# A change to a kernel

A Trainium2 kernel in raw Bass. Each change is traced through the code before it is run; then its result is given, and at the end why.

## The inputs

From the reference program:

~~~python
kernel_name = 'mk_gnn_ffn_d1_gnn_r8_880d69'
~~~

The reference program's inputs, by name, type and shape:

~~~text
x: float32 [1250, 512]
src: int32 [20000]
dst: int32 [20000]
L0_gnn_W1: float32 [512, 512]
L0_gnn_b1: float32 [512]
L0_gnn_W2: float32 [512, 512]
L0_gnn_b2: float32 [512]
L0_ffn_router_w: float32 [8, 512]
L0_ffn_router_b: float32 [8]
L0_ffn_fc1_w: float32 [8, 2048, 512]
L0_ffn_fc1_b: float32 [8, 2048]
L0_ffn_fc2_w: float32 [8, 512, 1024]
L0_ffn_fc2_b: float32 [8, 512]
~~~

## The kernel

This version passes the check below. Parts that the changes do not touch are left out, as marked.

~~~python
from contextlib import ExitStack
import concourse.bass as bass
from concourse import mybir
F32 = mybir.dt.float32
F32R = mybir.dt.float32r
BF16 = mybir.dt.bfloat16
FP8 = mybir.dt.float8e4
FP16 = mybir.dt.float16
I32 = mybir.dt.int32
ALU = mybir.AluOpType
ACT = mybir.ActivationFunctionType
AX = mybir.AxisListType
P = 128
N = 1250
D = 512
EDGES = 20000
NT = -(-N // P)
NP = NT * P
TAIL = N - (NT - 1) * P
EG = 4
GE = -(-EDGES // (EG * P))
ET = EG * GE
KD = D // P
EX = 8
TOP = 2
HID = 1024
CH = 6
PARTS_AT = (1, 3, 4, 6, 7, 8, 9)
ACT_CHUNKS = (1, 3, 2, 4, 5)
CW = KD * D
MAXT = (TOP * N + (P - 1) * EX + EX) // P
META = 4
ROW = D + META
EPS = 1e-5
NO_NODE = 4095
def build(nc, x, src, dst, W1, b1, W2, b2, rw, rb, wall, fc1b, fc2b, out):
    rows_dram = nc.dram_tensor("expert_rows", ((MAXT + 1) * P, ROW), F32).ap()
    with ExitStack() as ctx:
        def sb(name, shape, dt, c=ctx):
            return c.enter_context(nc.sbuf_tensor(name, shape, dt))
        def sem(name):
            return ctx.enter_context(nc.semaphore(name))
        ps = ctx.enter_context(nc.psum_tensor("ps", [P, 8, 512], F32))
        ident = sb("ident", [P, P], F32)
        xres = sb("xres", [P, NT, D], F32)
        gstart = sb("gstart", [1, EX + 1], I32)
        with nc.sbuf_tensor("raw", [P, CH, CW], F32) as raw:
            pass
        raw_in = [sem(f"raw_in{c}") for c in range(CH)]
        scattered = sem("scattered")
        out_stored = sem("out_stored")
        graph_block(nc, ctx, locals())
        expert_block(nc, ctx, locals())
def graph_block(nc, outer, env):
    x, src, dst, W1, b1, W2, b2, rw, rb, wall, fc2b, out = (env[k] for k in (
        "x", "src", "dst", "W1", "b1", "W2", "b2", "rw", "rb", "wall", "fc2b", "out"))
    ident, xres, raw, gstart, ps = (env[k] for k in ("ident", "xres", "raw", "gstart", "ps"))
    raw_in, scattered, out_stored, rows_dram = (env[k] for k in ("raw_in", "scattered", "out_stored", "rows_dram"))
    with ExitStack() as ctx:
        def sb(name, shape, dt):
            return ctx.enter_context(nc.sbuf_tensor(name, shape, dt))
        def sem(name):
            return ctx.enter_context(nc.semaphore(name))
        with (nc.sbuf_tensor("hot_d", [P, ET, P], BF16) as hot_d,
              nc.sbuf_tensor("flags", [P, NT * ET], BF16) as flags):
            pass
        with (nc.sbuf_tensor("hhi", [P, NT, D], F32R) as hhi,
              nc.sbuf_tensor("hlo", [P, NT, D], F32R) as hlo,
              nc.sbuf_tensor("dis_bc", [P, NP], F32) as dis_bc):
# ... lines 70 to 72 left out
        with nc.sbuf_tensor("CTx", [P, NT, NP], F32) as CTx:
            pass
        CT = sb("CT", [P, NT, NP], F32R)
        CTlo = sb("CTlo", [P, NT, NP], FP8)
        h = sb("h", [P, NT, D], F32)
        with (nc.sbuf_tensor("hot_s", [P, EG, NP], BF16) as hot_s,
              nc.sbuf_tensor("eyez", [P, 2 * NP], BF16) as eyez,
              nc.sbuf_tensor("iota", [P, NP], FP16) as iota,
              nc.sbuf_tensor("src_i", [P, ET], I32) as src_i,
              nc.sbuf_tensor("dst_i", [P, ET], I32) as dst_i):
            pass
        with nc.sbuf_tensor("ranges_row", [1, 2 * NP], F32) as spare:
            pass
        with nc.sbuf_tensor("h1T", [P, KD, NP], F32) as h1T:
            pass
        rows = sb("rows", [P, NT, ROW], F32)
        xn1 = rows[:, :, 0:D]
        blank = sb("blank", [P, ROW], F32)
        wts = sb("wts", [P, TOP, NT], F32)
        slots = sb("slots", [P, TOP, NT], I32)
        token = sb("token", [P, NT], F32)
        Wg = sb("Wg", [P, KD, D], F32)
        xn = sb("xn", [P, 2, D], F32)
        xnT = sb("xnT", [P, 2, KD, P], F32)
        b2_bc = sb("b2_bc", [P, D], F32)
# ... lines 98 to 113 left out
        t4 = sb("t4", [P, 4, NT], F32)
        ones_b = sb("ones_b", [P, P], BF16)
        ones_f = sb("ones_f", [P, P], F32)
        below = sb("below", [P, P], BF16)
        lg = sb("lg", [P, NT, EX], F32)
        valid = sb("valid", [P, NT], F32)
        iota_e = sb("iota_e", [P, NT, EX], F32)
        sc8 = sb("sc8", [P, 2, NT, EX], F32)
        top = sb("top", [P, TOP, NT, EX], F32)
        mx = sb("mx", [P, 6, NT], F32)
# ... lines 124 to 138 left out
        zero_out = sem("zero_out")
        pool_made = sem("pool_made")
# ... lines 141 to 146 left out
        xn_made = sem("xn_made")
# ... lines 148 to 174 left out
        lg_ps = sem("lg_ps")
        mem_made = sem("mem_made")
        rank_ps = sem("rank_ps")
        slots_made = sem("slots_made")
        cw_made = sem("cw_made")
        cwT_ps = sem("cwT_ps")
        cwT_made = sem("cwT_made")
        eb_ps = sem("eb_ps")
        GROUPS = [(0, 512), (512, 1024), (1024, NP)]
        bank = lambda i: ps[:, i, :]
# ... lines 185 to 187 left out
        def _(sp):
            sp.dma_start(dst_i[:, :], dst).then_inc(edges_in, 16)
            sp.dma_start(src_i[:, :], src).then_inc(edges_in, 16)
            xt = x[0:(NT - 1) * P, :].rearrange("(t p) d -> p t d", p=P)
            for i in range(3):
                sp.dma_start(xres[:, 3 * i:3 * i + 3, :], xt[:, 3 * i:3 * i + 3, :]).then_inc(x_in[i], 16)
            sp.dma_start(Wg[:, :, :], W1.rearrange("(k p) n -> p k n", p=P)).then_inc(w1_in, 16)
            sp.wait_ge(pool_made, 1)
            sp.dma_start(xres[0:TAIL, NT - 1, :], x[(NT - 1) * P:N, :]).then_inc(x_in[3], 16)
            sp.dma_start(b1c[:, :], b1).then_inc(consts_in, 16)
            sp.dma_start(rwT[:, :, :], rw.rearrange("(k p) e -> p k e", p=P)).then_inc(consts_in, 16)
            sp.dma_start(rb_bc[:, :], rb.partition_broadcast(P)).then_inc(consts_in, 16)
            sp.dma_start(b2_bc[:, :], b2.partition_broadcast(P)).then_inc(consts_in, 16)
            sp.wait_ge(pool_made, 18)
            for g in range(MAXT + 1):
                sp.dma_start(rows_dram[g * P:(g + 1) * P, :], blank[:, :]).then_inc(zero_out, 16)
            sp.dma_start(out[N:N + P, :], blank[:, 0:D]).then_inc(out_stored, 16)
            sp.wait_ge(h_ps, NT)
            sp.dma_start(Wg[:, :, :], W2.rearrange("(k p) n -> p k n", p=P)).then_inc(w2_in, 16)
            sp.wait_ge(hhi_made, NT)
            sp.wait_ge(hlo_made, NT)
            sp.dma_start(fc2b_sb, fc2b).then_inc(fc2b_in, 16)
            sp.wait_ge(agg2_ps, NT)
            for c in range(CH):
                sp.dma_start(raw[:, c, :], wall[c, :, :]).then_inc(raw_in[c], 16)
            for t in range(NT):
                n = P if t < NT - 1 else TAIL
                sp.wait_ge(agg2_out, NT + t + 1)
                sp.dma_start(out[t * P:t * P + n, :], xres[0:n, t, :]).then_inc(out_stored, 16)
        @block.gpsimd
        def _(pool):
            made = 0
            def step(ins):
                nonlocal made
                made += 1
                ins.then_inc(pool_made, 1)
                pool.wait_ge(pool_made, made)
            step(pool.memset(xres[:, NT - 1, :], 0.0))
            step(pool.memset(eyez[:, :], 0.0))
            mid = eyez[:, NP - P:NP]
            step(pool.affine_select(out=mid, in_=mid, compare_op=ALU.not_equal, fill=1.0, base=0,
                                    pattern=[[-1, P]], channel_multiplier=1))
            step(pool.memset(ident[:, :], 0.0))
            step(pool.affine_select(out=ident[:, :], in_=ident[:, :], compare_op=ALU.not_equal, fill=1.0,
                                    base=0, pattern=[[-1, P]], channel_multiplier=1))
            step(pool.memset(ones_b[:, :], 1.0))
            step(pool.iota(iota[:, :], pattern=[[1, NP]], base=1, channel_multiplier=0,
                           allow_small_or_imprecise_dtypes=True))
            step(pool.iota(spare[0:1, 0:GE], pattern=[[1, GE]], base=1, channel_multiplier=0,
                           allow_small_or_imprecise_dtypes=True))
            step(pool.iota(spare[0:1, GE:2 * GE], pattern=[[-1, GE]], base=GE, channel_multiplier=0,
                           allow_small_or_imprecise_dtypes=True))
            step(pool.memset(ones_f[:, :], 1.0))
            step(pool.affine_select(out=below[:, :], in_=ones_b[:, :], compare_op=ALU.is_gt, fill=0.0,
                                    base=0, pattern=[[1, P]], channel_multiplier=-1))
            step(pool.memset(valid[:, :], 1.0))
            step(pool.affine_select(out=valid[:, :], in_=valid[:, :], compare_op=ALU.is_gt, fill=0.0,
                                    base=N, pattern=[[-P, NT]], channel_multiplier=-1))
            step(pool.iota(iota_e[:, :, :], pattern=[[0, NT], [1, EX]], base=-EX, channel_multiplier=0,
                           allow_small_or_imprecise_dtypes=True))
            step(pool.iota(thr[:, :, :], pattern=[[0, EX], [P, NT]], base=0, channel_multiplier=0,
                           allow_small_or_imprecise_dtypes=True))
            step(pool.memset(blank[:, :], 0.0))
            step(pool.iota(blank[:, D:D + 1], pattern=[[0, 1]], base=N, channel_multiplier=1,
                           allow_small_or_imprecise_dtypes=True))
            step(pool.iota(token[:, :], pattern=[[P, NT]], base=0, channel_multiplier=1,
                           allow_small_or_imprecise_dtypes=True))
            for n in range(3 * NT):
                b, q = n // 3, n % 3
                m = min(4, NT - 4 * q)
                pool.wait_ge(ct_copied, n + 1)
                pool.wait_ge(ct_made, n + 1)
                pool.tensor_tensor(CTlo[:, 4 * q:4 * q + m, b * P:(b + 1) * P],
                                   xn[:, n % 2, 0:m * P].rearrange("p (k n) -> p k n", k=m),
                                   CT[:, 4 * q:4 * q + m, b * P:(b + 1) * P], ALU.subtract, saturate=False)\
                    .then_inc(ctlo_made, 1)
            pool.wait_ge(zero_out, 16 * (MAXT + 1))
            pool.wait_ge(slots_made, 1)
            for t in range(NT):
                n = P if t < NT - 1 else TAIL
                for k in range(TOP):
                    pool.indirect_dma_start(
                        rows_dram, bass.IndirectOffsetOnAxis(slots[0:n, k, t:t + 1], 0),
                        rows[0:n, t, :], None).then_inc(scattered, 16)
            pool.wait_ge(scattered, 16 * NT * TOP)
        @block.tensor
        def _(pe):
            pe.wait_ge(flags_made, 1)
# ... lines 276 to 280 left out
            def either(large, products):
                with pe.If(large != 0):
                    pe.wait_ge(whole_made, NT)
                    products(CTx, lambda part: part.bitcast(F32))
                with pe.Else():
                    products(CT, lambda part: part)
            def transposes(t, of, to):
                for k in range(KD):
                    tr = pe.transpose(to[:, k * P:(k + 1) * P], of[:, k * P:(k + 1) * P], ident[:, :])
                return tr
# ... lines 291 to 422 left out
            for t in range(NT):
                mm = pe.matmul(bank(5)[:, 0:EX], ones_b[:, :], mem_b[:, t, :], start=(t == 0),
                               stop=(t == NT - 1))
            mm.then_inc(rank_ps, 1)
            pe.wait_ge(fc2b_in, 16)
            pe.wait_ge(cw_made, 1)
            for t in range(NT + 2):
                if t < NT:
# ... lines 431 to 442 left out
            def root(n, to, of):
                act.wait_ge(var_made, n)
                act.activation(to, of, ACT.Sqrt).then_inc(root_made, 1)
# ... lines 446 to 513 left out
        def _(v):
            done = 0
            def link(ins):
                nonlocal done
                done += 1
                ins.then_inc(dve, 1)
                v.wait_ge(dve, done)
# ... lines 521 to 535 left out
            def stats(t):
                link(v.bn_stats(stat[:, :], xres[:, t, :]))
                link(v.bn_aggr(mv[:, t, :], stat[:, :]))
            def hot_d_part(i):
                a, b = ET * i // len(PARTS_AT), ET * (i + 1) // len(PARTS_AT)
                v.tensor_tensor(hot_d[:, a:b, :], iota[:, 0:P].unsqueeze(1).to_broadcast([P, b - a, P]),
                                dst_f[:, a:b].unsqueeze(2).to_broadcast([P, b - a, P]), ALU.is_equal)\
                 .then_inc(hot_d_made, 1)
# ... lines 544 to 547 left out
            def groups_used():
                v.wait_ge(flags_summed, 1)
                v.wait_ge(pool_made, 9)
                link(v.tensor_reduce(used, flat[0:1, 0:NT * ET].rearrange("p (b i j) -> p b i j", j=EG, b=NT),
                                     AX.X, ALU.max))
# ... lines 553 to 624 left out
            for t in range(NT):
                v.wait_ge(hhi_made, t + 1)
                v.scalar_tensor_tensor(hlo[:, t, :], h[:, t, :], dis[:, t:t + 1], hhi[:, t, :],
                                       ALU.mult, ALU.subtract).then_inc(hlo_made, 1)
            v.wait_ge(disbc_made, 1)
            n = 0
            for lo, hi in GROUPS:
                for j in range(KD):
                    v.wait_ge(agg1_ps, n + 1)
# ... lines 634 to 646 left out
            for m in range(NT):
# ... lines 648 to 657 left out
                v.tensor_scalar(xn1[:, m, :], xres[:, m, :], mv[:, m, 0:1], rs[:, m:m + 1],
                                ALU.subtract, ALU.mult).then_inc(xn_made, 1)
            v.wait_ge(lg_ps, NT)
            v.wait_ge(pool_made, 18)
            bc = lambda a: a.unsqueeze(2).to_broadcast([P, NT, EX])
            link(v.tensor_tensor(lg[:, :, :], bank(1)[:, 0:NT * EX].rearrange("p (t e) -> p t e", t=NT),
                                 rb_bc[:, :].unsqueeze(1).to_broadcast([P, NT, EX]), ALU.add))
            for k in range(TOP):
# ... lines 666 to 668 left out
                link(v.tensor_reduce(mx[:, 4, :], sc8[:, 1, :, :], AX.X, ALU.min))
                link(v.tensor_tensor(top[:, k, :, :], iota_e[:, :, :], bc(mx[:, 4, :]), ALU.is_equal))
                if k == 0:
                    v.tensor_scalar(rows[:, :, D + 1], mx[:, 4, :], 0.0, None, ALU.add)
                    link(v.scalar_tensor_tensor(lg[:, :, :], top[:, 0, :, :], -3.0e38, lg[:, :, :],
                                                ALU.mult, ALU.add))
            v.tensor_tensor(mx[:, 2, :], mx[:, 1, :], mx[:, 0, :], ALU.subtract).then_inc(var_made, 1)
            link(v.tensor_tensor(sc8[:, 0, :, :], top[:, 0, :, :], top[:, 1, :, :], ALU.add))
            v.tensor_tensor(mem_b[:, :, :], sc8[:, 0, :, :], bc(valid[:, :]), ALU.mult).then_inc(mem_made, 1)
            v.wait_ge(var_made, 6 + NT)
            v.wait_ge(root_made, 6 + NT)
            link(v.tensor_scalar(mx[:, 4, :], mx[:, 3, :], 1.0, None, ALU.add))
            link(v.reciprocal(wts[:, 0, :], mx[:, 4, :]))
            link(v.tensor_tensor(wts[:, 1, :], wts[:, 0, :], mx[:, 3, :], ALU.mult))
            v.tensor_scalar(rows[:, :, D], token[:, :], 0.0, None, ALU.add)
            v.tensor_scalar(rows[:, :, D + 2], wts[:, 0, :], 0.0, None, ALU.add)
            v.tensor_scalar(rows[:, :, D + 3], wts[:, 1, :], 0.0, None, ALU.add)
            v.wait_ge(rank_ps, 1)
            link(v.tensor_scalar(e8[:, 0, :], bank(5)[:, 0:EX], 1.0, None, ALU.max))
            link(v.tensor_tensor(cmp8[:, :, :], e8[:, 0, :].unsqueeze(2).to_broadcast([P, EX, NT]),
# ... lines 689 to 701 left out
            for k in range(TOP):
                link(v.tensor_tensor(sc8[:, 0, :, :], top[:, k, :, :], rank[:, :, :], ALU.mult))
                link(v.tensor_reduce(mx[:, 4, :], sc8[:, 0, :, :], AX.X, ALU.add))
                link(v.tensor_scalar(slots[:, k, :], mx[:, 4, :], 0.0, None, ALU.add))
            v.sem_inc(slots_made, 1)
            link(v.tensor_tensor(sc8[:, 0, :, :], top[:, 0, :, :], bc(wts[:, 0, :]), ALU.mult))
            link(v.tensor_tensor(sc8[:, 1, :, :], top[:, 1, :, :], bc(wts[:, 1, :]), ALU.mult))
            v.tensor_tensor(sc8[:, 0, :, :], sc8[:, 0, :, :], sc8[:, 1, :, :], ALU.add).then_inc(cw_made, 1)
            for t in range(NT):
                v.wait_ge(eb_ps, t + 1)
                v.tensor_tensor(xres[:, t, :], xres[:, t, :], bank((3, 4, 0)[t % 3]), ALU.add).then_inc(agg2_out, 1)
def expert_block(nc, outer, env):
    wall, fc1b, out = env["wall"], env["fc1b"], env["out"]
    ident, raw, gstart, ps = (env[k] for k in ("ident", "raw", "gstart", "ps"))
    raw_in, out_stored, rows_dram = env["raw_in"], env["out_stored"], env["rows_dram"]
    with ExitStack() as ctx:
        def sb(name, shape, dt):
            return ctx.enter_context(nc.sbuf_tensor(name, shape, dt))
        def sem(name):
            return ctx.enter_context(nc.semaphore(name))
        sb("raw_place2", [P, CH, CW], F32)
        whi = sb("whi", [P, CH, KD, D], F32R)
        wlo = sb("wlo", [P, CH, KD, D], F32R)
        bias = sb("bias", [P, 2, 2, D], F32)
        xg = sb("xg", [P, ROW], F32)
        meta = sb("meta", [P, META], F32)
        expert = sb("expert", [P, 1], F32)
        gated = sb("gated", [P, TOP], F32)
        row_w = sb("row_w", [P, 1], F32)
        row_i = sb("row_i", [P, 1], I32)
        xhi = sb("xhi", [P, KD, P], F32R)
# ... lines 733 to 745 left out
        x_loaded = sem("x_loaded")
        xT_ps = sem("xT_ps")
# ... lines 748 to 758 left out
        y_out = sem("y_out")
        y_added = sem("y_added")
        rows_set = sem("rows_set")
        expert_set = sem("expert_set")
        meta_used = sem("meta_used")
        meta_kept = sem("meta_kept")
        tick = sem("tick")
        XT, Y = 6, 7
        bank = lambda i: ps[:, i, :]
        chunk = lambda w, c: w[:, c, :, :].rearrange("p k n -> p (k n)")
        x_tiles = rows_dram.rearrange("(g p) d -> g p d", p=P)
        def hi_ready(eng, e, c):
            if c == 0:
                eng.wait_ge(hi_dve, e + 1)
            else:
                eng.wait_ge(hi_act, (CH - 1) * e + ACT_CHUNKS.index(c) + 1)
        def lo_ready(eng, e, c):
            if c < 3:
                eng.wait_ge(lo_dve, 3 * e + c + 1)
            else:
                eng.wait_ge(lo_pool, 3 * e + c - 2)
        def tiles(eng, e):
            first = eng.value_load(gstart[0:1, bass.ds(e, 1)], min_val=0, max_val=MAXT - 1)
            last = eng.value_load(gstart[0:1, bass.ds(e + 1, 1)], min_val=1, max_val=MAXT)
            return first, last
        block = ctx.enter_context(nc.Block())
        @block.sync
        def _(sp):
            def load_bias(e):
                sp.dma_start(bias[:, :, :, :].rearrange("p q g n -> p (q g n)"),
                             fc1b[bass.ds(e, 1), :].rearrange("a n -> (a n)").partition_broadcast(P))\
                  .then_inc(bias_in, 16)
            load_bias(0)
            with sp.Fori(0, EX - 1) as e:
                for c in range(CH):
                    hi_ready(sp, e, c)
                    sp.sem_inc(tick, 1)
                    lo_ready(sp, e, c)
                    sp.sem_inc(tick, 1)
                    sp.dma_start(raw[:, c, :], wall[bass.ds(e * CH + CH + c, 1), :, :]
                                 .rearrange("a p n -> (a p) n")).then_inc(raw_in[c], 16)
                sp.wait_ge(bias_free, e + 1)
                load_bias(e + 1)
        @block.gpsimd
        def _(pool):
            def add_y():
                pool.indirect_dma_start(out, bass.IndirectOffsetOnAxis(row_i[:, :], 0), ysb[:, :], None,
                                        compute_op=ALU.add).then_inc(y_added, 16)
            pool.iota(row_i[:, :], pattern=[[0, 1]], base=N, channel_multiplier=1)
            pool.memset(row_w[:, :], 0.0).then_inc(rows_set, 1)
            pool.wait_ge(rows_set, 1)
            pool.dma_start(ysb[0:1, :], rows_dram[0:1, 0:D]).then_inc(y_added, 16)
            pool.wait_ge(out_stored, 16 * (NT + 1))
            with pool.Fori(0, EX) as e:
                for c in (3, 4, 5):
                    hi_ready(pool, e, c)
                    pool.tensor_tensor(chunk(wlo, c), raw[:, c, :], chunk(whi, c), ALU.subtract)\
                        .then_inc(lo_pool, 1)
                first, last = tiles(pool, e)
                with pool.Fori(first, last) as g:
                    pool.wait_ge(y_out, g + 1)
                    pool.wait_ge(y_added, 16 * g + 16)
                    pool.sem_inc(tick, 1)
                    pool.wait_ge(meta_kept, g + 1)
                    pool.sem_inc(tick, 1)
                    add_y()
            total = pool.value_load(gstart[0:1, EX:EX + 1], min_val=1, max_val=MAXT)
            pool.wait_ge(y_out, total + 1)
            pool.wait_ge(y_added, 16 * total + 16)
            pool.sem_inc(tick, 1)
            pool.wait_ge(meta_kept, total + 1)
            pool.sem_inc(tick, 1)
            add_y()
            pool.wait_ge(y_added, 16 * total + 32)
            pool.sem_inc(tick, 1)
        @block.tensor
        def _(pe):
            def transposes(to, of):
                for k in range(KD):
                    tr = pe.transpose(to[:, k * P:(k + 1) * P], of[:, k * P:(k + 1) * P], ident[:, :])
                return tr
            pe.wait_ge(x_loaded, 16)
            transposes(bank(Y), xg).then_inc(y_ps, 1)
            transposes(bank(XT), xg).then_inc(xT_ps, 1)
            pe.sem_inc(fc1_ps, 1)
            def product(o, hi, lo, c, e=None, part=(0, 3 * KD), start=True, stop=True):
                steps = [(k, l, w) for l, w in ((hi, whi), (lo, whi), (hi, wlo)) for k in range(KD)]
                for n in range(*part):
                    if n == 0:
                        hi_ready(pe, e, c)
                    if n == 2 * KD:
                        lo_ready(pe, e, c)
                    k, l, w = steps[n]
                    mm = pe.matmul(o, l[:, k, :], w[:, c, k, :], start=start and n == 0,
                                   stop=stop and n == len(steps) - 1)
                return mm
            with pe.Fori(0, EX) as e:
                first, last = tiles(pe, e)
                with pe.Fori(first, last) as g:
                    def turn(q):
                        pe.wait_ge(a_made, 2 * g + q + 1)
                        transposes(bank(4 + q), a[:, q, :]).then_inc(aT_ps, 1)
                    pe.wait_ge(xhi_made, g + 1)
                    product(bank(0), xhi, xlo, 0, e, (0, KD), stop=False)
                    pe.wait_ge(xlo_made, g + 1)
                    product(bank(0), xhi, xlo, 0, e, (KD, 3 * KD)).then_inc(fc1_ps, 1)
                    for c in (1, 2):
                        product(bank(c), xhi, xlo, c, e).then_inc(fc1_ps, 1)
                    product(bank(3), xhi, xlo, 3, e, (0, KD), stop=False)
                    turn(0)
                    product(bank(3), xhi, xlo, 3, e, (KD, 3 * KD)).then_inc(fc1_ps, 1)
                    pe.wait_ge(ahi_made, 2 * g + 1)
                    pe.wait_ge(alo_made, 2 * g + 1)
                    pe.wait_ge(y_out, g + 1)
                    product(bank(Y), ahi[:, 0, :, :], alo[:, 0, :, :], 4, e, (0, 7), stop=False)
                    turn(1)
                    product(bank(Y), ahi[:, 0, :, :], alo[:, 0, :, :], 4, e, (7, 3 * KD), stop=False)
                    pe.wait_ge(x_loaded, 16 * g + 32)
                    transposes(bank(XT), xg).then_inc(xT_ps, 1)
                    pe.wait_ge(ahi_made, 2 * g + 2)
                    product(bank(Y), ahi[:, 1, :, :], alo[:, 1, :, :], 5, e, (0, KD), start=False, stop=False)
                    pe.wait_ge(alo_made, 2 * g + 2)
                    product(bank(Y), ahi[:, 1, :, :], alo[:, 1, :, :], 5, e, (KD, 3 * KD), start=False)\
                        .then_inc(y_ps, 1)
        @block.scalar
        def _(act):
            def load_x(g):
                act.wait_ge(meta_kept, g)
                act.dma_start(xg[:, :], x_tiles[bass.ds(g, 1), :, :].rearrange("a p d -> (a p) d"))\
                   .then_inc(x_loaded, 16)
            def weigh_y(g):
                act.wait_ge(y_added, 16 * g + 16)
                act.wait_ge(meta_kept, g + 1)
                act.wait_ge(y_ps, g + 1)
                act.activation(ysb[:, :], bank(Y), ACT.Copy, scale=row_w[:, :]).then_inc(y_out, 1)
            def copy_x(n):
                act.wait_ge(xT_ps, n)
                act.activation(xhi[:, :, :].rearrange("p k n -> p (k n)"), bank(XT), ACT.Copy)\
                   .then_inc(xhi_made, 1)
            act.dma_start(xg[:, :], x_tiles[0, :, :]).then_inc(x_loaded, 16)
            copy_x(1)
            act.wait_ge(rows_set, 1)
            act.preload_act_table(ACT.Silu)
            with act.Fori(0, EX) as e:
                for c in ACT_CHUNKS:
                    if c == 4:
                        first, last = tiles(act, e)
                        act.wait_ge(y_ps, first + 1)
                    act.wait_ge(raw_in[c], 16 * e + 16)
                    act.activation(chunk(whi, c), raw[:, c, :], ACT.Copy).then_inc(hi_act, 1)
                with act.Fori(first, last) as g:
                    act.wait_ge(xT_ps, g + 1)
                    load_x(g + 1)
                    weigh_y(g)
                    for q in range(2):
                        act.wait_ge(t1_made, 2 * g + q + 1)
                        act.activation(sl[:, q, :], t1[:, q, :], ACT.Silu).then_inc(sl_made, 1)
                        act.wait_ge(aT_ps, 2 * g + q + 1)
                        act.activation(ahi[:, q, :, :].rearrange("p k n -> p (k n)"), bank(4 + q), ACT.Copy)\
                           .then_inc(ahi_made, 1)
                    copy_x(g + 2)
            total = act.value_load(gstart[0:1, EX:EX + 1], min_val=1, max_val=MAXT)
            weigh_y(total)
        @block.vector
        def _(v):
            def lower_x(n):
                v.wait_ge(xhi_made, n)
                v.tensor_tensor(xlo[:, :, :].rearrange("p k n -> p (k n)"), bank(XT),
                                xhi[:, :, :].rearrange("p k n -> p (k n)"), ALU.subtract).then_inc(xlo_made, 1)
            def keep_meta():
                v.tensor_copy(meta[:, :], xg[:, D:ROW]).then_inc(meta_kept, 1)
            v.memset(expert[:, :], float(-EX)).then_inc(expert_set, 1)
            v.wait_ge(expert_set, 1)
            v.wait_ge(x_loaded, 16)
            keep_meta()
            lower_x(1)
            with v.Fori(0, EX) as e:
                v.wait_ge(raw_in[0], 16 * e + 16)
                v.tensor_copy(chunk(whi, 0), raw[:, 0, :]).then_inc(hi_dve, 1)
                for c in range(3):
                    if c == 2:
                        v.wait_ge(bias_in, 16 * e + 16)
                    hi_ready(v, e, c)
                    v.tensor_tensor(chunk(wlo, c), raw[:, c, :], chunk(whi, c), ALU.subtract).then_inc(lo_dve, 1)
                first, last = tiles(v, e)
                with v.Fori(first, last) as g:
                    def gate(q):
                        v.wait_ge(fc1_ps, 4 * g + 2 * q + 2)
                        v.tensor_tensor(t1[:, q, :], bank(2 * q), bias[:, q, 0, :], ALU.add).then_inc(t1_made, 1)
                    def up(q):
                        v.wait_ge(fc1_ps, 4 * g + 2 * q + 3)
                        v.tensor_tensor(a[:, q, :], bank(2 * q + 1), bias[:, q, 1, :], ALU.add)\
                         .then_inc(u_made, 1)
                        v.wait_ge(u_made, 2 * g + q + 1)
                        v.wait_ge(sl_made, 2 * g + q + 1)
                        v.tensor_tensor(a[:, q, :], a[:, q, :], sl[:, q, :], ALU.mult).then_inc(a_made, 1)
                    def lower_a(q):
                        v.wait_ge(ahi_made, 2 * g + q + 1)
                        v.tensor_tensor(alo[:, q, :, :].rearrange("p k n -> p (k n)"), bank(4 + q),
                                        ahi[:, q, :, :].rearrange("p k n -> p (k n)"), ALU.subtract)\
                         .then_inc(alo_made, 1)
                    gate(0)
                    up(0)
                    gate(1)
                    lower_a(0)
                    up(1)
                    lower_a(1)
                    lower_x(g + 2)
                    v.wait_ge(y_added, 16 * g + 32)
                    v.tensor_scalar(row_i[:, :], meta[:, 0:1], 0.0, None, ALU.add).then_inc(meta_used, 1)
                    v.scalar_tensor_tensor(gated[:, 0:1], meta[:, 1:2], expert[:, :], meta[:, 2:3],
                                           ALU.is_equal, ALU.mult).then_inc(meta_used, 1)
                    v.scalar_tensor_tensor(gated[:, 1:2], meta[:, 1:2], expert[:, :], meta[:, 3:4],
                                           ALU.not_equal, ALU.mult).then_inc(meta_used, 1)
                    v.wait_ge(meta_used, 3 * g + 3)
                    v.tensor_tensor(row_w[:, :], gated[:, 0:1], gated[:, 1:2], ALU.add)
                    keep_meta()
                v.sem_inc(bias_free, 1)
                v.tensor_scalar(expert[:, :], expert[:, :], 1.0, None, ALU.add).then_inc(expert_set, 1)
                v.wait_ge(expert_set, e + 2)
def kernel(**inputs):
    import numpy as np
    import concourse.bacc as bacc
    from concourse.bass_utils import run_bass_kernel_spmd
    arr = {k: np.asarray(v) for k, v in inputs.items()}
    def edges(a, pad):
        whole = np.full(ET * P, pad, np.int32)
        whole[:EDGES] = a
        return np.ascontiguousarray(whole.reshape(ET, P).T)
    fc1 = arr["L0_ffn_fc1_w"].reshape(EX, 2, 2, D, KD, P).transpose(0, 2, 1, 5, 4, 3).reshape(EX, 4, P, CW)
    fc2 = arr["L0_ffn_fc2_w"].reshape(EX, D, 2, KD, P).transpose(0, 2, 4, 3, 1).reshape(EX, 2, P, CW)
    arrays = {
        "x": arr["x"],
        "src": edges(arr["src"], 0),
        "dst": edges(arr["dst"], NO_NODE),
        "W1": arr["L0_gnn_W1"],
        "b1": np.ascontiguousarray(arr["L0_gnn_b1"].reshape(KD, P).T),
        "W2": arr["L0_gnn_W2"],
        "b2": arr["L0_gnn_b2"],
        "rw": np.ascontiguousarray(arr["L0_ffn_router_w"].T),
        "rb": arr["L0_ffn_router_b"],
        "wall": np.ascontiguousarray(np.concatenate([fc1, fc2], axis=1).reshape(EX * CH, P, CW)),
        "fc1b": np.ascontiguousarray(
            arr["L0_ffn_fc1_b"].reshape(EX, 2, 2, D).transpose(0, 2, 1, 3).reshape(EX, 4 * D)),
        "fc2b": arr["L0_ffn_fc2_b"],
    }
    nc = bacc.Bacc("TRN2", target_bir_lowering=False, num_devices=1)
    args = [nc.dram_tensor(f"in_{k}", a.shape, mybir.dt.from_np(a.dtype), kind="ExternalInput").ap()
            for k, a in arrays.items()]
    out = nc.dram_tensor("out", (N + P, D), F32, kind="ExternalOutput").ap()
    build(nc, *args, out)
    r = run_bass_kernel_spmd(nc, [{f"in_{k}": a for k, a in arrays.items()}], core_ids=[0])
    return r.results[0]["out"][:N]
~~~

## The check

Each version is built for the chip and then run in the instruction-level simulator with its race detector on. The run must end, and the outputs must be finite and agree with the reference within bounds. A version can fail by a data race, a semaphore race, a deadlock, NaN or inf, wrong values, a read of memory that it has not written, or a refusal by the build. The simulator fills memory that was never written with NaN and refuses most reads of bytes that still belong to an earlier tile.

## Change 1, to the kernel above

~~~diff
--- before.py
+++ after.py
@@ -29,12 +29,11 @@
 ACT_CHUNKS = (1, 3, 2, 4, 5)
 CW = KD * D
 MAXT = (TOP * N + (P - 1) * EX + EX) // P
-META = 4
-ROW = D + META
+GT = MAXT + 2
 EPS = 1e-5
 NO_NODE = 4095
 def build(nc, x, src, dst, W1, b1, W2, b2, rw, rb, wall, fc1b, fc2b, out):
-    rows_dram = nc.dram_tensor("expert_rows", ((MAXT + 1) * P, ROW), F32).ap()
+    rows_dram = nc.dram_tensor("expert_inputs", (N + P, D), F32).ap()
     with ExitStack() as ctx:
         def sb(name, shape, dt, c=ctx):
             return c.enter_context(nc.sbuf_tensor(name, shape, dt))
@@ -43,19 +42,23 @@
         ps = ctx.enter_context(nc.psum_tensor("ps", [P, 8, 512], F32))
         ident = sb("ident", [P, P], F32)
         xres = sb("xres", [P, NT, D], F32)
+        tok_i = sb("tok_i", [P, GT], I32)
+        tok_w = sb("tok_w", [P, GT], F32)
         gstart = sb("gstart", [1, EX + 1], I32)
         with nc.sbuf_tensor("raw", [P, CH, CW], F32) as raw:
             pass
         raw_in = [sem(f"raw_in{c}") for c in range(CH)]
-        scattered = sem("scattered")
+        rows_stored = sem("rows_stored")
         out_stored = sem("out_stored")
         graph_block(nc, ctx, locals())
         expert_block(nc, ctx, locals())
 def graph_block(nc, outer, env):
     x, src, dst, W1, b1, W2, b2, rw, rb, wall, fc2b, out = (env[k] for k in (
         "x", "src", "dst", "W1", "b1", "W2", "b2", "rw", "rb", "wall", "fc2b", "out"))
-    ident, xres, raw, gstart, ps = (env[k] for k in ("ident", "xres", "raw", "gstart", "ps"))
-    raw_in, scattered, out_stored, rows_dram = (env[k] for k in ("raw_in", "scattered", "out_stored", "rows_dram"))
+    ident, xres, raw, tok_i, tok_w, gstart, ps = (env[k] for k in (
+        "ident", "xres", "raw", "tok_i", "tok_w", "gstart", "ps"))
+    raw_in, rows_stored, out_stored, rows_dram = (env[k] for k in (
+        "raw_in", "rows_stored", "out_stored", "rows_dram"))
     with ExitStack() as ctx:
         def sb(name, shape, dt):
             return ctx.enter_context(nc.sbuf_tensor(name, shape, dt))
@@ -83,14 +86,20 @@
             pass
         with nc.sbuf_tensor("ranges_row", [1, 2 * NP], F32) as spare:
             pass
-        with nc.sbuf_tensor("h1T", [P, KD, NP], F32) as h1T:
-            pass
-        rows = sb("rows", [P, NT, ROW], F32)
-        xn1 = rows[:, :, 0:D]
-        blank = sb("blank", [P, ROW], F32)
+        h1T = sb("h1T", [P, KD, NP], F32)
+        xn1 = h1T[:, :, :].rearrange("p a b -> p (a b)").rearrange("p (t d) -> p t d", t=NT)
         wts = sb("wts", [P, TOP, NT], F32)
-        slots = sb("slots", [P, TOP, NT], I32)
+        slot = sb("slot", [P, TOP, NT], I32)
+        part_i = sb("part_i", [P, 2, TOP, NT], I32)
+        part_f = sb("part_f", [P, 2, TOP, NT], F32)
         token = sb("token", [P, NT], F32)
+        iota_g = sb("iota_g", [P, NT, GT], F32)
+        pad_row = sb("pad_row", [P, 1], F32)
+        ct_flat = CTx[:, :, :].rearrange("p k n -> p (k n)")
+        at_place = ct_flat[:, 0:TOP * NT * P].rearrange("p (k t n) -> p k t n", k=TOP, t=NT)
+        in_tile = ct_flat[:, TOP * NT * P:TOP * NT * (P + 3 * GT)].rearrange(
+            "p (k t q g) -> p k t q g", k=TOP, t=NT, q=3)
+        id_w = sb("id_w", [P, 2, GT], F32)
         Wg = sb("Wg", [P, KD, D], F32)
         xn = sb("xn", [P, 2, D], F32)
         xnT = sb("xnT", [P, 2, KD, P], F32)
@@ -114,6 +123,7 @@
         t4 = sb("t4", [P, 4, NT], F32)
         ones_b = sb("ones_b", [P, P], BF16)
         ones_f = sb("ones_f", [P, P], F32)
+        iota_p = sb("iota_p", [P, P], F32)
         below = sb("below", [P, P], BF16)
         lg = sb("lg", [P, NT, EX], F32)
         valid = sb("valid", [P, NT], F32)
@@ -175,7 +185,8 @@
         lg_ps = sem("lg_ps")
         mem_made = sem("mem_made")
         rank_ps = sem("rank_ps")
-        slots_made = sem("slots_made")
+        spots_made = sem("spots_made")
+        table_ps = sem("table_ps")
         cw_made = sem("cw_made")
         cwT_ps = sem("cwT_ps")
         cwT_made = sem("cwT_made")
@@ -198,18 +209,23 @@
             sp.dma_start(rwT[:, :, :], rw.rearrange("(k p) e -> p k e", p=P)).then_inc(consts_in, 16)
             sp.dma_start(rb_bc[:, :], rb.partition_broadcast(P)).then_inc(consts_in, 16)
             sp.dma_start(b2_bc[:, :], b2.partition_broadcast(P)).then_inc(consts_in, 16)
-            sp.wait_ge(pool_made, 18)
-            for g in range(MAXT + 1):
-                sp.dma_start(rows_dram[g * P:(g + 1) * P, :], blank[:, :]).then_inc(zero_out, 16)
-            sp.dma_start(out[N:N + P, :], blank[:, 0:D]).then_inc(out_stored, 16)
+            sp.wait_ge(pool_made, 3)
+            zeros = eyez[:, 0:2 * D].bitcast(F32)
+            sp.dma_start(rows_dram[N:N + P, :], zeros).then_inc(zero_out, 16)
+            sp.dma_start(out[N:N + P, :], zeros).then_inc(zero_out, 16)
             sp.wait_ge(h_ps, NT)
             sp.dma_start(Wg[:, :, :], W2.rearrange("(k p) n -> p k n", p=P)).then_inc(w2_in, 16)
             sp.wait_ge(hhi_made, NT)
             sp.wait_ge(hlo_made, NT)
             sp.dma_start(fc2b_sb, fc2b).then_inc(fc2b_in, 16)
+            for t in range(NT):
+                n = P if t < NT - 1 else TAIL
+                sp.wait_ge(xn_made, NT + t + 1)
+                sp.dma_start(rows_dram[t * P:t * P + n, :], xn1[0:n, t, :]).then_inc(rows_stored, 16)
             sp.wait_ge(agg2_ps, NT)
             for c in range(CH):
                 sp.dma_start(raw[:, c, :], wall[c, :, :]).then_inc(raw_in[c], 16)
+            sp.wait_ge(rows_stored, 16 * NT)
             for t in range(NT):
                 n = P if t < NT - 1 else TAIL
                 sp.wait_ge(agg2_out, NT + t + 1)
@@ -247,10 +263,13 @@
                            allow_small_or_imprecise_dtypes=True))
             step(pool.iota(thr[:, :, :], pattern=[[0, EX], [P, NT]], base=0, channel_multiplier=0,
                            allow_small_or_imprecise_dtypes=True))
-            step(pool.memset(blank[:, :], 0.0))
-            step(pool.iota(blank[:, D:D + 1], pattern=[[0, 1]], base=N, channel_multiplier=1,
+            step(pool.iota(token[:, :], pattern=[[P, NT]], base=1, channel_multiplier=1,
                            allow_small_or_imprecise_dtypes=True))
-            step(pool.iota(token[:, :], pattern=[[P, NT]], base=0, channel_multiplier=1,
+            step(pool.iota(iota_g[:, :, :], pattern=[[0, NT], [1, GT]], base=0, channel_multiplier=0,
+                           allow_small_or_imprecise_dtypes=True))
+            step(pool.iota(iota_p[:, :], pattern=[[1, P]], base=1, channel_multiplier=0,
+                           allow_small_or_imprecise_dtypes=True))
+            step(pool.iota(pad_row[:, :], pattern=[[0, 1]], base=N + 1, channel_multiplier=1,
                            allow_small_or_imprecise_dtypes=True))
             for n in range(3 * NT):
                 b, q = n // 3, n % 3
@@ -261,15 +280,6 @@
                                    xn[:, n % 2, 0:m * P].rearrange("p (k n) -> p k n", k=m),
                                    CT[:, 4 * q:4 * q + m, b * P:(b + 1) * P], ALU.subtract, saturate=False)\
                     .then_inc(ctlo_made, 1)
-            pool.wait_ge(zero_out, 16 * (MAXT + 1))
-            pool.wait_ge(slots_made, 1)
-            for t in range(NT):
-                n = P if t < NT - 1 else TAIL
-                for k in range(TOP):
-                    pool.indirect_dma_start(
-                        rows_dram, bass.IndirectOffsetOnAxis(slots[0:n, k, t:t + 1], 0),
-                        rows[0:n, t, :], None).then_inc(scattered, 16)
-            pool.wait_ge(scattered, 16 * NT * TOP)
         @block.tensor
         def _(pe):
             pe.wait_ge(flags_made, 1)
@@ -424,6 +434,13 @@
                 mm = pe.matmul(bank(5)[:, 0:EX], ones_b[:, :], mem_b[:, t, :], start=(t == 0),
                                stop=(t == NT - 1))
             mm.then_inc(rank_ps, 1)
+            pe.wait_ge(spots_made, 1)
+            for i in range(TOP * NT):
+                k, t = i % TOP, i // TOP
+                mm = pe.matmul(bank(1)[:, 0:2 * GT], at_place[:, k, t, :],
+                               in_tile[:, k, t, 1:3, :].rearrange("p q g -> p (q g)"),
+                               start=(i == 0), stop=(i == TOP * NT - 1))
+            mm.then_inc(table_ps, 1)
             pe.wait_ge(fc2b_in, 16)
             pe.wait_ge(cw_made, 1)
             for t in range(NT + 2):
@@ -627,6 +644,7 @@
                 v.scalar_tensor_tensor(hlo[:, t, :], h[:, t, :], dis[:, t:t + 1], hhi[:, t, :],
                                        ALU.mult, ALU.subtract).then_inc(hlo_made, 1)
             v.wait_ge(disbc_made, 1)
+            v.wait_ge(zero_out, 32)
             n = 0
             for lo, hi in GROUPS:
                 for j in range(KD):
@@ -658,7 +676,7 @@
                 v.tensor_scalar(xn1[:, m, :], xres[:, m, :], mv[:, m, 0:1], rs[:, m:m + 1],
                                 ALU.subtract, ALU.mult).then_inc(xn_made, 1)
             v.wait_ge(lg_ps, NT)
-            v.wait_ge(pool_made, 18)
+            v.wait_ge(pool_made, 19)
             bc = lambda a: a.unsqueeze(2).to_broadcast([P, NT, EX])
             link(v.tensor_tensor(lg[:, :, :], bank(1)[:, 0:NT * EX].rearrange("p (t e) -> p t e", t=NT),
                                  rb_bc[:, :].unsqueeze(1).to_broadcast([P, NT, EX]), ALU.add))
@@ -669,7 +687,6 @@
                 link(v.tensor_reduce(mx[:, 4, :], sc8[:, 1, :, :], AX.X, ALU.min))
                 link(v.tensor_tensor(top[:, k, :, :], iota_e[:, :, :], bc(mx[:, 4, :]), ALU.is_equal))
                 if k == 0:
-                    v.tensor_scalar(rows[:, :, D + 1], mx[:, 4, :], 0.0, None, ALU.add)
                     link(v.scalar_tensor_tensor(lg[:, :, :], top[:, 0, :, :], -3.0e38, lg[:, :, :],
                                                 ALU.mult, ALU.add))
             v.tensor_tensor(mx[:, 2, :], mx[:, 1, :], mx[:, 0, :], ALU.subtract).then_inc(var_made, 1)
@@ -680,9 +697,9 @@
             link(v.tensor_scalar(mx[:, 4, :], mx[:, 3, :], 1.0, None, ALU.add))
             link(v.reciprocal(wts[:, 0, :], mx[:, 4, :]))
             link(v.tensor_tensor(wts[:, 1, :], wts[:, 0, :], mx[:, 3, :], ALU.mult))
-            v.tensor_scalar(rows[:, :, D], token[:, :], 0.0, None, ALU.add)
-            v.tensor_scalar(rows[:, :, D + 2], wts[:, 0, :], 0.0, None, ALU.add)
-            v.tensor_scalar(rows[:, :, D + 3], wts[:, 1, :], 0.0, None, ALU.add)
+            for q in (wts[:, 0, :], wts[:, 1, :], token[:, :]):
+                f = v.tensor_tensor(q, q, valid[:, :], ALU.mult)
+            link(f)
             v.wait_ge(rank_ps, 1)
             link(v.tensor_scalar(e8[:, 0, :], bank(5)[:, 0:EX], 1.0, None, ALU.max))
             link(v.tensor_tensor(cmp8[:, :, :], e8[:, 0, :].unsqueeze(2).to_broadcast([P, EX, NT]),
@@ -702,18 +719,37 @@
             for k in range(TOP):
                 link(v.tensor_tensor(sc8[:, 0, :, :], top[:, k, :, :], rank[:, :, :], ALU.mult))
                 link(v.tensor_reduce(mx[:, 4, :], sc8[:, 0, :, :], AX.X, ALU.add))
-                link(v.tensor_scalar(slots[:, k, :], mx[:, 4, :], 0.0, None, ALU.add))
-            v.sem_inc(slots_made, 1)
+                link(v.tensor_scalar(slot[:, k, :], mx[:, 4, :], 0.0, None, ALU.add))
+            v.tensor_scalar(part_i[:, 0, :, :], slot[:, :, :], P.bit_length() - 1, None, ALU.arith_shift_right)
+            link(v.tensor_scalar(part_i[:, 1, :, :], slot[:, :, :], P - 1, None, ALU.bitwise_and))
+            v.tensor_scalar(part_f[:, 0, :, :], part_i[:, 0, :, :], 0.0, None, ALU.add)
+            link(v.tensor_scalar(part_f[:, 1, :, :], part_i[:, 1, :, :], 1.0, None, ALU.add))
+            for k in range(TOP):
+                over = lambda a, n: a.unsqueeze(2).to_broadcast([P, NT, n])
+                v.tensor_tensor(at_place[:, k, :, :], iota_p[:, :].unsqueeze(1).to_broadcast([P, NT, P]),
+                                over(part_f[:, 1, k, :], P), ALU.is_equal)
+                link(v.tensor_tensor(in_tile[:, k, :, 0, :], iota_g[:, :, :], over(part_f[:, 0, k, :], GT),
+                                     ALU.is_equal))
+                v.tensor_tensor(in_tile[:, k, :, 1, :], in_tile[:, k, :, 0, :], over(token[:, :], GT), ALU.mult)
+                link(v.tensor_tensor(in_tile[:, k, :, 2, :], in_tile[:, k, :, 0, :], over(wts[:, k, :], GT),
+                                     ALU.mult))
+            v.sem_inc(spots_made, 1)
             link(v.tensor_tensor(sc8[:, 0, :, :], top[:, 0, :, :], bc(wts[:, 0, :]), ALU.mult))
             link(v.tensor_tensor(sc8[:, 1, :, :], top[:, 1, :, :], bc(wts[:, 1, :]), ALU.mult))
             v.tensor_tensor(sc8[:, 0, :, :], sc8[:, 0, :, :], sc8[:, 1, :, :], ALU.add).then_inc(cw_made, 1)
+            v.wait_ge(table_ps, 1)
+            v.tensor_copy(tok_w[:, :], bank(1)[:, GT:2 * GT])
+            link(v.tensor_copy(id_w[:, 0, :], bank(1)[:, 0:GT]))
+            link(v.tensor_scalar(id_w[:, 1, :], id_w[:, 0, :], 0.0, pad_row[:, :], ALU.is_equal, ALU.mult))
+            v.scalar_tensor_tensor(tok_i[:, :], id_w[:, 0, :], -1.0, id_w[:, 1, :], ALU.add, ALU.add)
             for t in range(NT):
                 v.wait_ge(eb_ps, t + 1)
                 v.tensor_tensor(xres[:, t, :], xres[:, t, :], bank((3, 4, 0)[t % 3]), ALU.add).then_inc(agg2_out, 1)
 def expert_block(nc, outer, env):
     wall, fc1b, out = env["wall"], env["fc1b"], env["out"]
-    ident, raw, gstart, ps = (env[k] for k in ("ident", "raw", "gstart", "ps"))
-    raw_in, out_stored, rows_dram = env["raw_in"], env["out_stored"], env["rows_dram"]
+    ident, raw, tok_i, tok_w, gstart, ps = (env[k] for k in ("ident", "raw", "tok_i", "tok_w", "gstart", "ps"))
+    raw_in, rows_stored, out_stored, rows_dram = (env[k] for k in (
+        "raw_in", "rows_stored", "out_stored", "rows_dram"))
     with ExitStack() as ctx:
         def sb(name, shape, dt):
             return ctx.enter_context(nc.sbuf_tensor(name, shape, dt))
@@ -723,10 +759,8 @@
         whi = sb("whi", [P, CH, KD, D], F32R)
         wlo = sb("wlo", [P, CH, KD, D], F32R)
         bias = sb("bias", [P, 2, 2, D], F32)
-        xg = sb("xg", [P, ROW], F32)
-        meta = sb("meta", [P, META], F32)
-        expert = sb("expert", [P, 1], F32)
-        gated = sb("gated", [P, TOP], F32)
+        xg = sb("xg", [P, D], F32)
+        next_i = sb("next_i", [P, 1], I32)
         row_w = sb("row_w", [P, 1], F32)
         row_i = sb("row_i", [P, 1], I32)
         xhi = sb("xhi", [P, KD, P], F32R)
@@ -759,14 +793,11 @@
         y_out = sem("y_out")
         y_added = sem("y_added")
         rows_set = sem("rows_set")
-        expert_set = sem("expert_set")
-        meta_used = sem("meta_used")
-        meta_kept = sem("meta_kept")
+        next_set = sem("next_set")
         tick = sem("tick")
         XT, Y = 6, 7
         bank = lambda i: ps[:, i, :]
         chunk = lambda w, c: w[:, c, :, :].rearrange("p k n -> p (k n)")
-        x_tiles = rows_dram.rearrange("(g p) d -> g p d", p=P)
         def hi_ready(eng, e, c):
             if c == 0:
                 eng.wait_ge(hi_dve, e + 1)
@@ -804,11 +835,20 @@
             def add_y():
                 pool.indirect_dma_start(out, bass.IndirectOffsetOnAxis(row_i[:, :], 0), ysb[:, :], None,
                                         compute_op=ALU.add).then_inc(y_added, 16)
+            def load_x(n):
+                pool.wait_ge(next_set, n)
+                pool.sem_inc(tick, 1)
+                pool.indirect_dma_start(xg[:, :], None, rows_dram,
+                                        bass.IndirectOffsetOnAxis(next_i[:, :], 0)).then_inc(x_loaded, 16)
+            pool.wait_ge(rows_stored, 16 * NT)
+            load_x(1)
             pool.iota(row_i[:, :], pattern=[[0, 1]], base=N, channel_multiplier=1)
             pool.memset(row_w[:, :], 0.0).then_inc(rows_set, 1)
             pool.wait_ge(rows_set, 1)
             pool.dma_start(ysb[0:1, :], rows_dram[0:1, 0:D]).then_inc(y_added, 16)
-            pool.wait_ge(out_stored, 16 * (NT + 1))
+            pool.wait_ge(out_stored, 16 * NT)
+            pool.wait_ge(xT_ps, 1)
+            load_x(2)
             with pool.Fori(0, EX) as e:
                 for c in (3, 4, 5):
                     hi_ready(pool, e, c)
@@ -819,14 +859,13 @@
                     pool.wait_ge(y_out, g + 1)
                     pool.wait_ge(y_added, 16 * g + 16)
                     pool.sem_inc(tick, 1)
-                    pool.wait_ge(meta_kept, g + 1)
+                    add_y()
+                    pool.wait_ge(xT_ps, g + 2)
                     pool.sem_inc(tick, 1)
-                    add_y()
+                    load_x(g + 3)
             total = pool.value_load(gstart[0:1, EX:EX + 1], min_val=1, max_val=MAXT)
             pool.wait_ge(y_out, total + 1)
             pool.wait_ge(y_added, 16 * total + 16)
-            pool.sem_inc(tick, 1)
-            pool.wait_ge(meta_kept, total + 1)
             pool.sem_inc(tick, 1)
             add_y()
             pool.wait_ge(y_added, 16 * total + 32)
@@ -882,22 +921,16 @@
                         .then_inc(y_ps, 1)
         @block.scalar
         def _(act):
-            def load_x(g):
-                act.wait_ge(meta_kept, g)
-                act.dma_start(xg[:, :], x_tiles[bass.ds(g, 1), :, :].rearrange("a p d -> (a p) d"))\
-                   .then_inc(x_loaded, 16)
             def weigh_y(g):
                 act.wait_ge(y_added, 16 * g + 16)
-                act.wait_ge(meta_kept, g + 1)
+                act.wait_ge(rows_set, g + 1)
                 act.wait_ge(y_ps, g + 1)
                 act.activation(ysb[:, :], bank(Y), ACT.Copy, scale=row_w[:, :]).then_inc(y_out, 1)
             def copy_x(n):
                 act.wait_ge(xT_ps, n)
                 act.activation(xhi[:, :, :].rearrange("p k n -> p (k n)"), bank(XT), ACT.Copy)\
                    .then_inc(xhi_made, 1)
-            act.dma_start(xg[:, :], x_tiles[0, :, :]).then_inc(x_loaded, 16)
             copy_x(1)
-            act.wait_ge(rows_set, 1)
             act.preload_act_table(ACT.Silu)
             with act.Fori(0, EX) as e:
                 for c in ACT_CHUNKS:
@@ -907,8 +940,6 @@
                     act.wait_ge(raw_in[c], 16 * e + 16)
                     act.activation(chunk(whi, c), raw[:, c, :], ACT.Copy).then_inc(hi_act, 1)
                 with act.Fori(first, last) as g:
-                    act.wait_ge(xT_ps, g + 1)
-                    load_x(g + 1)
                     weigh_y(g)
                     for q in range(2):
                         act.wait_ge(t1_made, 2 * g + q + 1)
@@ -925,12 +956,12 @@
                 v.wait_ge(xhi_made, n)
                 v.tensor_tensor(xlo[:, :, :].rearrange("p k n -> p (k n)"), bank(XT),
                                 xhi[:, :, :].rearrange("p k n -> p (k n)"), ALU.subtract).then_inc(xlo_made, 1)
-            def keep_meta():
-                v.tensor_copy(meta[:, :], xg[:, D:ROW]).then_inc(meta_kept, 1)
-            v.memset(expert[:, :], float(-EX)).then_inc(expert_set, 1)
-            v.wait_ge(expert_set, 1)
+            def set_next(n):
+                v.tensor_scalar(next_i[:, :], tok_i[:, bass.ds(n - 1, 1)], 0.0, None, ALU.add)\
+                 .then_inc(next_set, 1)
+            set_next(1)
             v.wait_ge(x_loaded, 16)
-            keep_meta()
+            set_next(2)
             lower_x(1)
             with v.Fori(0, EX) as e:
                 v.wait_ge(raw_in[0], 16 * e + 16)
@@ -963,19 +994,14 @@
                     lower_a(0)
                     up(1)
                     lower_a(1)
+                    v.wait_ge(y_added, 16 * g + 32)
+                    v.tensor_scalar(row_i[:, :], tok_i[:, bass.ds(g, 1)], 0.0, None, ALU.add)
+                    v.tensor_scalar(row_w[:, :], tok_w[:, bass.ds(g, 1)], 0.0, None, ALU.add)\
+                     .then_inc(rows_set, 1)
                     lower_x(g + 2)
-                    v.wait_ge(y_added, 16 * g + 32)
-                    v.tensor_scalar(row_i[:, :], meta[:, 0:1], 0.0, None, ALU.add).then_inc(meta_used, 1)
-                    v.scalar_tensor_tensor(gated[:, 0:1], meta[:, 1:2], expert[:, :], meta[:, 2:3],
-                                           ALU.is_equal, ALU.mult).then_inc(meta_used, 1)
-                    v.scalar_tensor_tensor(gated[:, 1:2], meta[:, 1:2], expert[:, :], meta[:, 3:4],
-                                           ALU.not_equal, ALU.mult).then_inc(meta_used, 1)
-                    v.wait_ge(meta_used, 3 * g + 3)
-                    v.tensor_tensor(row_w[:, :], gated[:, 0:1], gated[:, 1:2], ALU.add)
-                    keep_meta()
+                    v.wait_ge(x_loaded, 16 * g + 32)
+                    set_next(g + 3)
                 v.sem_inc(bias_free, 1)
-                v.tensor_scalar(expert[:, :], expert[:, :], 1.0, None, ALU.add).then_inc(expert_set, 1)
-                v.wait_ge(expert_set, e + 2)
 def kernel(**inputs):
     import numpy as np
     import concourse.bacc as bacc
~~~

### Trace

1. Hunks in order.
- Constants: `META`, `ROW` go; `GT = MAXT + 2`. `rows_dram` becomes `(N + P, D)`. `tok_i`, `tok_w` are added outside both blocks. `scattered` becomes `rows_stored`.
- Graph buffers: `rows`, `blank` go; `h1T` is kept, with `xn1` a view of it. New: `slot`, `part_i`, `part_f`, `iota_g`, `iota_p`, `pad_row`, `id_w`; `at_place`, `in_tile` are views of `CTx`.
- SP: zero stores come from `eyez`; normalised rows are stored under `rows_stored`.
- Pool: new iotas, scatter removed. PE: 20 matmuls into bank 1, `table_ps`.
- DVE: a `zero_out` wait, `pool_made` 19, masks, split slots, one-hots, table evacuation.
- Expert block: gathers move to Pool via `next_i`; `meta_*`, `expert_set`, `gated` go; row writes move before `lower_x`.

2. Sizes. MAXT = (2500 + 1016 + 8)//128 = 27, so GT = 29. `h1T` holds 4*1280 = 5120 words and `xn1` needs 10*512 = 5120. `ct_flat` has 12800 words; `at_place` takes 0..2560 and `in_tile` 2560..20*(128+87) = 4300. The difference 1740 = 2*10*3*29. Shapes agree. The matmul output is 58 fp32 columns, inside one bank.

3. `pool_made` count. Thirteen steps reach the second `valid`, `iota_e` is 14, `thr` 15, `token` 16, `iota_g` 17, `iota_p` 18, `pad_row` 19. DVE's wait of 19 covers every new table. SP's wait of 3 covers the `eyez` memset (2) and the select on columns 1152..1279 (3). `zeros` uses columns 0..1023, all zero, and 1024 bf16 are 512 fp32.

4. Can `h1T` overwrite `eyez` while the zero DMAs read it? From a common start, `hot_s` takes 10240 bytes and `eyez` 10240..15360, while `h1T` spans 20480. `v.wait_ge(zero_out, 32)` stands before the loop on `agg1_ps`. Both DMAs use that semaphore and 32 is the full sum, which the Trainium skill gives as the only proof that a DMA has finished. The lines storing `h1T` (634 to 646) are left out; the printed wait precedes that loop. The last old buffer ends at 19200, below what follows `h1T`.

5. Does `xn1` overwrite live `h1T`? `h1T` feeds the second product, whose result the second aggregation consumes; the `xn1` write normalises `xres` after that. aggregate2 is partly left out. The old `rows` started at this same place, so `xn1` already took over these bytes before the change. The new reader is SP's store, gated by `xn_made` at NT + t + 1; the first NT increments belong to left-out code.

6. Are `CTx` bytes free when `at_place` is written? They alias `CT`, read by the aggregation matmuls and by Pool's `CTlo` subtract. The writes follow `v.wait_ge(lg_ps, NT)` and `rank_ps`; the logits depend on `xn1` of every tile, hence on all aggregation products. Whether a left-out buffer also aliases `CTx` is not visible.

7. Raw reload order on SP: row stores wait `xn_made` up to 20, then `agg2_ps`, then raw loads. Nothing DVE needs for `xn_made` comes from raw. `rows_stored` 160 is awaited by SP before the output stores and again by Pool. No cycle.

8. Table values. For slot 300, `part_i` is 2 and 44; `part_f` is 2 and 45. `iota_p` starts at 1, so place 44 matches; `iota_g` starts at 0, so tile 2 matches. The shift and the AND are on int32 in and out, which the Trainium skill describes as raw-bit and exact. `token` is id + 1, multiplied by `valid`; padding rows add zero to whatever cell they hit. An empty cell gives 0, so `id_w[1]` = 1251 + p and `tok_i` = -1 + 1251 + p = N + p. A filled cell gives the id. Ids up to 1250 are exact in fp32. Could a padding node's NaN survive the mask? Node rows are contracted in the aggregation, so a non-finite padding row would already ruin every output; its input is memset to 0.

9. Same-engine reads. `link(f)` follows three in-place masks; each later reader of `token` or `wts` comes after it. `in_tile[...0]` is linked before both multiplies. `part_i` and `part_f` are linked on the second write of each pair, and earlier DVE work precedes it in the FIFO. `id_w[0]`, then `id_w[1]`, are each linked. `spots_made` follows the last link.

10. Bank 1. DVE read the logits there before `spots_made`, so PE's 20 matmuls start after it. First has `start`, last `stop`. DVE reads after `table_ps`. Could PE's next work, the cwT transposes, hit bank 1 during that read? Their bank is on left-out lines (431 to 442); the printed `eb` banks are 3, 4, 0 and rank uses 5. This stays unseen and cannot be counted as a fault. PE waits `spots_made` then `cw_made`; DVE raises both before waiting `table_ps`, so no deadlock.

11. Expert start. DVE `set_next(1)` raises `next_set` to 1; Pool gathers load 1; x_loaded = 16; PE makes Y and XT transposes, xT_ps = 1; DVE `set_next(2)` after 16; Pool loads 2 after xT_ps 1, when both transposes of `xg` are done. Zeroed `out` pad rows are covered by DVE's `zero_out` wait and the block end, so 16*NT for `out_stored` is right.

12. Trip g = 0. ACT `weigh_y(0)` needs y_added 16, rows_set 1, y_ps 1: all met; y_out = 1. Pool adds zeros to rows N..N+127, y_added = 32, then waits xT_ps 2. PE gets x_loaded 32 from load 2. DVE waits y_added 32, writes `row_i`, `row_w`, rows_set = 2; then `lower_x(2)` and `set_next(3)`; Pool issues load 3. In trip 1, `weigh_y(1)` needs rows_set 2 and y_ps 2, and `add_y` follows y_out 2, so it sees tile 0's rows.

13. Middle trip g = 13. Load 15 was issued in trip 12, giving x_loaded 240 = 16*13+32, which PE takes for xT_ps 15. DVE rewrites `next_i` only after x_loaded 240, so load 15's offset read is over. `row_w` is rewritten after y_added 240, which follows y_out 14, so ACT's read is over. At an expert boundary Pool's wlo work needs only ACT copies, whose y_ps wait PE can meet with a load already issued.

14. Last trip g = 26. `set_next(29)` reads column 28 of 29; `tok_i[:, g]` reads 26. Load total + 2 targets padding rows and nobody reads it; it overwrites `xg` after xT_ps total + 1, so no reader is exposed. Each `next_set`, `rows_set` and `x_loaded` increment is gated by the consumer of the previous count: Pool's initial `rows_set` precedes its first add, which precedes DVE's first increment.

15. Accumulate indices. A token appears once per expert and pads are N + p with distinct p, so one add names each row once, as the Trainium skill requires of scatter indices. Consecutive adds are separated by y_added.

16. Space. The graph block drops 22704 bytes and adds about 22700 with a further 232 outside; growth is a few hundred bytes and the full total cannot be formed. The expert block loses several small tensors.

17. Weighing. No printed line shows a fault. The riskiest new access is the reuse of `CTx` and bank 1 for the table, closed by `v.wait_ge(lg_ps, NT)`, `spots_made` and `table_ps`; the left-out cwT bank and buffer aliases remain as doubt. The forecast is a pass.

Verdict before the run: it passes the check (chance of passing: 77 in 100).

### Result

The version passed the check.

## Why change 1 passed

A near version failed with a data race:

~~~text
RaceCondition: Single-core race (core 0)
WRITE(next_i) without proper synchronization with prior op READ(h1T) that updates rows_stored to 160, but this WRITE only waited on rows_stored >= 0. The prior op is SDMA packets on HWDGE queue of SP (qSPDynamicHW) engines 0,1,2,3,4,5,6,7,8,9,10,11,12,13 (#24 on engine 0).
Prior Instruction I-91 :  SP DMACopy wait:S[xn_made]>=20 out=[dt.float32@expert_inputs_set+589824:[[512, 98], [1, 512]]] in=[dt.float32@h1T_set+4608:[[5120, 98], [1, 512]]] queue=qSPDynamicHW mode=Copy oob_is_err=True cce_op=AluOpType.bypass single_packet=False ant_dge_precooked=True  update:S[rows_stored]+=16
[cut]
~~~

From that version to this one:

~~~diff
--- before.py
+++ after.py
@@ -226,4 +226,5 @@
             for c in range(CH):
                 sp.dma_start(raw[:, c, :], wall[c, :, :]).then_inc(raw_in[c], 16)
+            sp.wait_ge(rows_stored, 16 * NT)
             for t in range(NT):
                 n = P if t < NT - 1 else TAIL
~~~

The riskiest spot is SBUF reuse between the two blocks. SP's new stores read `xn1`, a view of `h1T`, which belongs to `graph_block`'s ExitStack; `expert_block` then allocates `next_i`, and the near version's message pairs a write of `next_i` with a read of `h1T`. DVE's `set_next(1)` has no wait in front of it, and Pool's `pool.wait_ge(rows_stored, 16 * NT)` holds only Pool. In this version SP itself waits for 160 before its output stores, so SP cannot leave the first block while a store still reads `h1T`; DVE's ordering then likely comes through the block end, whose code is not printed.

The near version lacks exactly that SP line. Its message names the tenth store: 98 rows, source `h1T_set+4608` (9 * 512), bringing `rows_stored` to 160, against a write that waited for `rows_stored >= 0`.

The deciding rule is in the Trainium skill: only the full completion count shows that a DMA has finished, and issue does not. Before the change the scatter read `rows` at this place, and Pool's final `pool.wait_ge(scattered, 16 * NT * TOP)` drained it. `xres` needs no such drain, since it is allocated outside both blocks.

On a chip. No chip run of this version is shown, and a pass in the simulator leaves that open.

The trace in hindsight. Step 7 quotes the deciding wait, "awaited by SP before the output stores and again by Pool", but uses it only to exclude a cycle. No step asks which `expert_block` tensor takes over the bytes of `h1T`, so the risk shown by the near version was passed over; steps 11 to 14 order `next_i` only against its own users. The last step's riskiest access, `CTx` and bank 1, is a different place. Step 5 rested on left-out aggregate2, step 6 on unseen aliases of `CTx`, and step 10 on the unseen cwT bank; the pass settles those doubts for the simulator only. Step 16 forms no full total, and the build found room.

To carry over. When a change makes an SP DMA read a buffer whose space a later block reuses, check that a wait that proves that DMA complete (here its full count) stands before the block ends, or before the first write by every engine that reuses the bytes; a wait on one other engine in the later block does not hold the rest.
